# A change to a kernel

A Trainium2 kernel in raw Bass. Each change is traced through the code before it is run; then its result is given, and at the end why.

## The inputs

From the reference program:

~~~python
kernel_name = 'mk_metaformer_d2_conv_nchw256_r4_e6bd26'
~~~

The reference program's inputs, by name, type and shape:

~~~text
x: float32 [8, 64, 32, 32]
L0_conv_Wq: float32 [128, 64]
L0_conv_bq: float32 [128]
L0_conv_Wk: float32 [16, 64]
L0_conv_bk: float32 [16]
L0_conv_Wv: float32 [16, 64]
L0_conv_bv: float32 [16]
L0_conv_Wout: float32 [64, 128]
L0_conv_bout: float32 [64]
L0_ffn_Wr: float32 [64, 8]
L0_ffn_br: float32 [8]
L0_ffn_W1: float32 [8, 64, 128]
L0_ffn_b1: float32 [8, 128]
L0_ffn_W2: float32 [8, 128, 64]
L0_ffn_b2: float32 [8, 64]
L0_ffn_gamma: float32 [64]
L0_ffn_beta: float32 [64]
L1_conv_weight: float32 [64, 64, 3, 3]
L1_ffn_gate_w: float32 [64, 8]
L1_ffn_gate_b: float32 [8]
L1_ffn_W1: float32 [8, 64, 128]
L1_ffn_b1: float32 [8, 128]
L1_ffn_W2: float32 [8, 128, 64]
L1_ffn_b2: float32 [8, 64]
~~~

## The kernel

This version passes the check below. Parts that the changes do not touch are left out, as marked.

~~~python
from contextlib import ExitStack
import numpy as np
import concourse.bass as bass
from concourse import mybir
F32 = mybir.dt.float32
F32R = mybir.dt.float32r
I32 = mybir.dt.int32
ALU = mybir.AluOpType
ACT = mybir.ActivationFunctionType
X = mybir.AxisListType.X
B, C, H, W = 8, 64, 32, 32
S = H * W
P = 128
TILES = S // P
PAIRS = B // 2
HEADS, KD = 8, 16
E, F = 8, 128
UNITS = 4 * PAIRS
UT_ = 2
HALF = S // 2
# ... lines 21 to 23 left out
K_ID, K_CEN, K_IC, K_HEAD, K_REV, K_PAIR, K_HL = 0, 128, 256, 512, 520, 528, 530
# ... lines 25 to 27 left out
class Steps:
    def __init__(self, eng, sem, base):
        self.eng, self.sem, self.base, self.n = eng, sem, base, 0
    def done(self, instruction):
        instruction.then_inc(self.sem, 1)
        self.n += 1
    def wait(self):
        self.eng.wait_ge(self.sem, self.base + self.n)
def ge(eng, sem, value):
    if not isinstance(value, int) or value > 0:
        eng.wait_ge(sem, value)
# ... lines 39 to 52 left out
    vec=(
        "a_normalise+1 b_probs f_gated9-1 b_first f_gated10-1 b_second b_weights f_gated11-1 a_sum+2 f_gated12-1 "
        "f_gated13-1 a_ss0+2 f_gated14-1 f_gated15-1 a_zn+2 b_residual+1 b_centre+1 f_gated0 f_gated1 b_ss+1 "
        "a_residual+2 f_gated2 f_gated3 b_normalise+1 f_gated4 a_centre+2 f_gated5 f_gated6 a_ss1+2 b_logits+1 "
        "f_gated7 f_gated8"
    ).split(),
# ... lines 59 to 65 left out
ATTENTION_PLAN = dict(
    pool=(
        "qnorm0 rstd2_2-1 qnorm1 ulo2-1 rstd2_3-1 rstd1_0+1 ulo3-1 rstd1_1+1 rstd2_0 qnorm2 ulo0 rstd2_1 qnorm3 "
        "ulo1"
    ).split(),
    pe=(
# ... lines 72 to 78 stand in the diff
        "sum_squares2_1 query_sum3 key_max+1 normalise2_1 query_max1+1 query_sum0+1 key_norm+1 sum_squares2_2 "
        "query_sum1+1 pick_context+1 normalise2_2 block_diagonal+1 set_layer0+1 set_layer1-1 set_conv "
        "sum_squares2_3 sum_squares1_0+2 query_max2+1 normalise2_3 sum_squares1_1+2 normalise1_0+2 set_bq+2 "
        "query_sum2+1"
    ).split(),
    act=(
# ... lines 85 to 91 stand in the diff
def parts_of(plan):
    for token in plan:
        name = token.rstrip("0123456789").rstrip("+-") if "+" in token or "-" in token else token
# ... lines 95 to 99 left out
def periods(eng, plan, parts):
    def image_exists(name, b, ahead):
        return 0 <= b + ahead < B
    assert sorted(parts) == sorted(name for name, _ in parts_of(plan))
    for b in range(-MOST_AHEAD, MOST_AHEAD):
        period(b, b % 2, plan, parts, image_exists)
    with eng.Fori(0, (B - 2 * MOST_AHEAD) // 2) as i:
        for par in range(2):
            period(eng.snap(2 * i + (MOST_AHEAD + par)), par, plan, parts, lambda name, b, ahead: True)
    for b in range(B - MOST_AHEAD, B + MOST_AHEAD):
        period(b, b % 2, plan, parts, image_exists)
def pair_periods(name, parts):
    parts, plan = dict(parts), ATTENTION_PLAN[name]
    assert sorted(parts) == sorted(name for name, _ in parts_of(plan))
    for p in range(-MOST_AHEAD, PAIRS + MOST_AHEAD):
        period(p, p % 2, plan, parts,
               lambda name, p, ahead: p + ahead == 0 or 0 < p + ahead < PAIRS and not name.startswith("set_"))
def largest(vec, steps, p, n, vals, rev, m, eq, rank, q, onehot):
    wide = [p, n, E]
    steps.wait()
    steps.done(vec.tensor_reduce(m, vals, X, ALU.max))
    steps.wait()
    if n == 1:
        steps.done(vec.scalar_tensor_tensor(rank, vals, m, rev.unsqueeze(1), ALU.is_equal, ALU.mult))
    else:
        steps.done(vec.tensor_tensor(eq, vals, m.unsqueeze(2).broadcast_to(wide), ALU.is_equal))
        steps.wait()
        steps.done(vec.tensor_tensor(rank, eq, rev.unsqueeze(1).broadcast_to(wide), ALU.mult))
    steps.wait()
    steps.done(vec.tensor_reduce(q, rank, X, ALU.max))
    steps.wait()
    steps.done(vec.tensor_tensor(onehot, rank, q.unsqueeze(2).broadcast_to(wide), ALU.is_equal))
def without(vec, steps, rest, first, probs):
    steps.wait()
    steps.done(vec.scalar_tensor_tensor(rest, first, -2.0, probs, ALU.mult, ALU.add))
def build(nc, x, consts, wqb, bq2, wkv, bkv, wout, bout2, wr, br, w1a, b1a, w2ta, b2ta, gammab, betab,
          wconv, wcs, gw, gbb, w1b, b1b, w2b, b2b, selb, out):
    ctx = ExitStack()
    with ctx:
        def sb(name, shape, dt=F32):
            return ctx.enter_context(nc.sbuf_tensor(name, shape, dt))
# ... lines 141 to 144 left out
        K = sb("K", [P, K_N])
        ident = K[:, K_ID:K_ID + P]
        cen = K[:, K_CEN:K_CEN + P]
        ic = K[:, K_IC:K_IC + 256]
# ... lines 149 to 154 left out
        ones = sb("ones", [E, P])
# ... lines 156 to 168 left out
        W1A = sb("W1A", [P, E, 2, F], F32R)
        B1A = sb("B1A", [F, E])
        HB = sb("HB", [F, 2, HALF])
# ... lines 172 to 178 stand in the diff
        WC = sb("WC", [P, 3, 5, C], F32R)
        WCS = W1stage[:, 0:5, :].rearrange("p a n -> p (a n)")[:, 0:C * TAPS]
        CSCALE = sb("CSCALE", [P, 1])
# ... lines 182 to 193 left out
        XC = sb("XC", [P, PAIRS, S])
        T = sb("T", [P, B, TILES, C])
        U = sb("U", [P, B, TILES, C])
        UTR = sb("UTR", [P, B, S], F32R)
        XR = T[:, :, :, :].rearrange("p (q i) t c -> p q (i t c)", i=2)
        usum = sb("usum", [P, B, 4])
# ... lines 200 to 205 left out
        KV = sb("KV", [C, S])
# ... lines 207 to 215 left out
        QS = sb("QS", [P, 2, 512])
# ... lines 217 to 219 left out
        SQ2 = sb("SQ2", [P, 2, 4, C])
# ... lines 221 to 224 left out
        pow_half = sb("pow_half", [P, 2 * TILES])
        u8 = sb("u8", [P, E])
        R = sb("R", [E, 32, E])
# ... lines 228 to 240 stand in the diff
        W2S = sb("W2S", [F, 2, C])
        HA = XC[:, 0:2, :]
        ZA, SQA, ZN, ZG = (tiles(XN[:, k // 2, (k % 2) * HALF:(k % 2 + 1) * HALF]) for k in range(4))
# ... lines 244 to 252 left out
        CV = sb("CV", [P, HALF])
# ... lines 254 to 269 left out
        ZC = QS[:, 1, :]
        OUT = W1stage[0:C, :, :].rearrange("p a n -> p (a n)")
        ps = ctx.enter_context(nc.psum_tensor("ps", [P, 8, HALF], F32))
        s = {name: sem(name) for name in (
            "ld_const", "ld_x0", "ld_x", "ld_att", "ld_ffn0", "ld_conv", "ld_ffn1", "ld_w1b", "ld_sel", "memsets", "set_dve", "set_w2",
            "set_woc", "set_bo", "set_wocev", "set_w2ev", "set_b2ev",
            "x", "centred", "sq1", "ss1", "var1", "rstd1", "xn_tok", "xnT", "xn", "kv_ps", "kv", "kmax", "kexp",
# ... lines 277 to 283 stand in the diff
            "b_elo", "b_eT", "b_et", "b_gate", "b_lg", "b_exp", "b_top", "b_cw", "b_cwT", "b_cwt",
            "f_h", "f_gelu", "f_cw", "f_hg", "f_start", "f_w2", "f_out", "f_stored",
        )}
        block = ctx.enter_context(nc.Block())
# ... lines 288 to 293 stand in the diff
            return ap.bitcast(F32)
        SET_BQ, SET_BO, SET_W1A, SET_SIGNS, SET_CONV, SET_W1B, SET_F1 = 3, 5, 7, 9, 11, 13, 20
        LD_ATT, LD_FFN0, LD_FFN1 = 6 * 16, 8 * 16, 5 * 16
        @block.sync
        def _(sp):
# ... lines 299 to 305 left out
            for dst, src in ((WR[:, :], wr), (BR[:, :], br), (W1stage[:, :, :], w1a), (B1A[:, :], b1a),
                             (W2TA[:, :, :], w2ta), (B2TA[:, :], b2ta), (GAMMA[:, :], gammab), (BETA[:, :], betab)):
                sp.dma_start(dst, src).then_inc(s["ld_ffn0"], 16)
# ... lines 309 to 316 left out
            with sp.Fori(0, B) as b:
                sp.wait_ge(s["f_out"], b + 1)
                sp.dma_start(out[bass.ds(b, 1), :, :].rearrange("a c n -> c (a n)"), OUT).then_inc(s["f_stored"], 16)
            sp.wait_ge(s["f_stored"], 16 * B)
        @block.gpsimd
        def _(pool):
            for tile, value in ((pow_half[:, :], -0.5), (ones[:, :], 1.0), (f32(ones_r[:, :]), 1.0),
# ... lines 324 to 329 left out
                def part(p, par):
                    cols = slice(h * TILES, (h + 1) * TILES)
                    rstd(var1[:, cols], rstd1_[:, cols], TILES, 2 * p + h + 1, "var1", "rstd1")
                return part
            def qnorm(g):
                def part(p, par):
                    n = 4 * p + g
                    pool.wait_ge(s["rqsum"], n + 1)
                    q = QS[:, n % 2, :].rearrange("p (g d) -> p g d", d=KD)
                    pool.tensor_tensor(q, q, rqsum[:, n % 2, :].unsqueeze(2).broadcast_to([P, 32, KD]), ALU.mult)\
                        .then_inc(s["qnorm"], 1)
                return part
            def rstd2_(g):
                def part(p, par):
                    n = 4 * p + g
                    rstd(var2[:, n % 2, :], rstd2[:, n % 2, :], 4, n + 1, "var2", "rstd2")
                return part
            def ulo(g):
                def part(p, par):
                    n, k = 4 * p + g, g % 2
                    pool.wait_ge(s["uhi"], n + 1)
                    hi = f32(US[:, k, :, 0, :]).rearrange("p (j b) c -> p b j c", b=2)
                    lo = US[:, k, :, 1, :].rearrange("p (j b) c -> p b j c", b=2)
                    for i in range(2):
                        ins = pool.tensor_tensor(lo[:, i], U[:, 2 * p + i, UT_ * g:UT_ * g + UT_, :], hi[:, i],
                                                 ALU.subtract)
                    ins.then_inc(s["ulo"], 1)
                return part
            pool.wait_ge(s["memsets"], 1)
            pair_periods("pool", [(f"rstd1_{h}", rstd1(h)) for h in range(2)]
                         + [(f"{name}{g}", part(g)) for g in range(4)
# ... lines 361 to 374 stand in the diff
                rstd(varB[:, :], rstdB[:, :], TILES, b + 1, "b_var", "b_rstd")
            periods(pool, PLAN["pool"], dict(
                [("a_rstd0", a_rstd(0)), ("a_rstd1", a_rstd(1)), ("b_rstd", b_rstd)]))
        @block.tensor
        def _(pe):
            mm = pe.matmul
            def centre(h):
                def part(p, par):
# ... lines 383 to 387 left out
                    for t in range(4 * h, 4 * h + 4):
                        ins = mm(SA[:, t * P:(t + 1) * P], XC[:, p, t * P:(t + 1) * P], cen, start=True, stop=True)
                    ins.then_inc(s["centred"], 1)
                return part
            def xn_to_channels(h):
                def part(p, par):
                    pe.wait_ge(s["xn_tok"], 2 * p + h + 1)
                    for t in range(4 * h, 4 * h + 4):
                        ins = pe.transpose(SA[:, t * P:(t + 1) * P], XNT[:, t, :], ident)
                    ins.then_inc(s["xnT"], 1)
                return part
            def keys_values(h):
                def part(p, par):
                    pe.wait_ge(s["xn"], 2 * p + h + 1)
                    if p == 0:
                        pe.wait_ge(s["ld_att"], LD_ATT)
                    mm(ps[0:C, h, :], WKV[:, :], XN[:, p % 2, h * HALF:(h + 1) * HALF], start=True, stop=True)\
                        .then_inc(s["kv_ps"], 1)
                return part
            def kv_to_tokens(p, par):
                pe.wait_ge(s["kexp"], p + 1)
                for t in range(TILES):
                    ins = pe.transpose(SA[:, t * C:(t + 1) * C], KV[:, t * P:(t + 1) * P], ident[0:C, 0:C])
                ins.then_inc(s["kvT_ps"], 1)
            def context(p, par):
                pe.wait_ge(s["kvT"], p + 1)
                for t in range(TILES):
                    ins = mm(ps[0:32, 1, 0:32], KVT[:, t, 0:32], KVT[:, t, 32:64], start=(t == 0), stop=(t == TILES - 1))
                ins.then_inc(s["ctx"], 1)
            def context_turned(p, par):
# ... lines 418 to 420 left out
            def context_out(p, par):
# ... lines 422 to 428 left out
            def queries(g):
                def part(p, par):
# ... lines 431 to 437 left out
                    if n >= 2:
                        pe.wait_ge(s["qsub"], n - 1)
# ... lines 440 to 447 left out
                def part(p, par):
                    n = 4 * p + g
                    pe.wait_ge(s["qnorm"], n + 1)
                    if n >= 1:
                        pe.wait_ge(s["qT"], n)
                    for r in range(4):
                        ins = pe.transpose(ps[:, QT_BANK, r * P:(r + 1) * P], QS[:, n % 2, r * P:(r + 1) * P], ident)
                    ins.then_inc(s["qT_ps"], 1)
                return part
            def residual(g):
                def part(p, par):
# ... lines 459 to 465 left out
                    mm(a, ones_r[:, :], BOR, start=True, stop=False, skip_group_check=True)
                    for j in range(UT_):
                        t = UT_ * g + j
                        ins = mm(a[:, j * 256:(j + 1) * 256], XC[:, p, t * P:(t + 1) * P], ic, start=False, stop=False,
# ... lines 470 to 472 left out
            def attend(g):
                def part(p, par):
# ... lines 475 to 478 left out
                    for r in range(4):
                        ins = mm(a[:, r * P:(r + 1) * P], QT[:, n % 2, r, :], M[:, p % 2, r % 2, :],
# ... lines 481 to 483 left out
            def u_to_channels(g):
                def part(p, par):
# ... lines 486 to 489 left out
                    for r in range(4):
                        ins = pe.transpose(ps[:, UT_BANK, r * P:(r + 1) * P].bitcast(F32R),
# ... lines 492 to 494 left out
            def set_outputs(p, par):
                pe.wait_ge(s["ld_const"], 16)
# ... lines 497 to 503 stand in the diff
                            ("context_out", context_out)]
# ... lines 505 to 517 stand in the diff
            rp.done(mm(r_ps[0:E, 0:E], u8[:, :], WR[:, :], start=True, stop=True))
            pe.wait_ge(s["router_dve"], RD_P1)
            rp.done(mm(r_ps[0:E, 0:E], ones[:, 0:E], R[:, 1, :], start=True, stop=True))
            pe.wait_ge(s["router_dve"], RD_D2)
            rp.done(mm(ps[:, UT_BANK, 0:4 * B], ones[:, :], D2[:, :, :].rearrange("p b k -> p (b k)"),
                       start=True, stop=True))
            pe.wait_ge(s["router_dve"], RD_WD)
# ... lines 525 to 551 stand in the diff
            def a_z_turned(b, par):
                pe.wait_ge(s["a_zc"], b + 1)
                for j in range(4):
                    ins = pe.transpose(ps[:, A_BANK, j * P:(j + 1) * P], ZC[:, j * P:(j + 1) * P], ident)
                ins.then_inc(s["a_zT"], 1)
            def a_vT(h):
                def part(b, par):
                    pe.wait_ge(s["a_vlo"], b + 1)
                    ge(pe, s["a_img"], 2 * b + h)
                    for j in range(4):
                        ins = pe.transpose(ps[:, V_BANK, j * P:(j + 1) * P].bitcast(F32R),
                                           VS[:, 4 * h + j].rearrange("p k c -> p (k c)"), ident_r[:, :])
                    ins.then_inc(s["a_vT"], 1)
                return part
            def b_conv(k):
                def part(b, par):
                    if k == 0:
                        pe.wait_ge(s["a_img"], 2 * b + 2)
                        ge(pe, s["b_cwt"], 2 * b)
                    for r in range(2 * k, 2 * k + 2):
                        for dx in range(3):
                            ins = mm(ps[:, B_BANK, :],
# ... lines 574 to 579 left out
            def b_to_tokens(b, par):
                pe.wait_ge(s["b_cv"], b + 1)
                for j in range(4):
                    ins = pe.transpose(ps[:, B_BANK, j * P:(j + 1) * P], CV[:, j * P:(j + 1) * P], ident)
                ins.then_inc(s["b_cvT"], 1)
            def b_to_channels(h):
                def part(b, par):
                    pe.wait_ge(s["b_elo"], b + 1)
                    if h == 1:
                        pe.wait_ge(s["b_et"], 2 * b + 1)
                    for j in range(4):
                        ins = pe.transpose(ps[:, B_BANK, j * P:(j + 1) * P].bitcast(F32R),
                                           ES[:, 2 * j + h].rearrange("p k c -> p (k c)"), ident_r[:, :])
                    ins.then_inc(s["b_eT"], 1)
# ... lines 594 to 601 left out
                def part(b, par):
                    pe.wait_ge(s["b_cw"], 2 * (b + 1))
                    if h == 1:
                        pe.wait_ge(s["b_cwt"], 2 * b + 1)
                    for j in range(4):
                        ins = pe.transpose(ps[0:32, B_BANK, j * P:(j + 1) * P].bitcast(F32R),
                                           CWS[:, 4 * h + j].rearrange("p k e -> p (k e)"), ident_r[:, :])
                    ins.then_inc(s["b_cwT"], 1)
# ... lines 610 to 613 left out
                def part(b, par):
                    if m == 0:
                        pe.wait_ge(s["b_cwt"], 2 * (b + 1))
                    ge(pe, s["f_gelu"], 16 * b + m - 1)
                    for w in range(2):
                        ins = mm(ps[:, H_BANK[m % 2], :], W1B[:, e, w, :], ET[:, par, c * HALF:(c + 1) * HALF],
                                 start=(w == 0), stop=(w == 1))
                    ins.then_inc(s["f_h"], 1)
# ... lines 622 to 624 left out
                def part(b, par):
                    ge(pe, s["f_hg"], 16 * b + m - 1)
                    mm(ps[:, CW_BANK[m % 2], :], SEL[:, e, :], CWT[:, par, c * HALF:(c + 1) * HALF],
                       start=True, stop=True).then_inc(s["f_cw"], 1)
# ... lines 629 to 639 left out
                def part(b, par):
                    pe.wait_ge(s["f_hg"], 16 * b + 2 * e + 2)
                    for c in range(2):
                        ins = mm(acc[c * C:(c + 1) * C, :], W2B[:, e, :], HG[:, (2 * e + c) % 4, :],
                                 start=False, stop=(e == E - 1), skip_group_check=True)
                    ins.then_inc(s["f_w2"], 1)
# ... lines 646 to 659 left out
        def _(vec):
            vr = vec.tensor_reduce
            tt = vec.tensor_tensor
            st = steps_of(vec, s["set_dve"])
            def split(hi, lo, whole):
                st.done(vec.tensor_copy(hi, whole))
                st.wait()
                st.done(tt(lo, whole, f32(hi), ALU.subtract))
            def bias_rows(rows, src):
# ... lines 669 to 671 left out
                st.wait()
# ... lines 673 to 683 left out
            def set_layer0(p, par):
                vec.wait_ge(s["ld_ffn0"], LD_FFN0)
                split(W1A[:, :, 0, :], W1A[:, :, 1, :], W1stage[:, :, :])
                assert st.n == SET_W1A
            def set_conv(p, par):
                vec.wait_ge(s["ld_conv"], 16)
                st.done(vec.tensor_scalar(WCstage, WCstage, 0.0, 2.0, ALU.is_gt, ALU.mult))
                st.wait()
# ... lines 692 to 697 left out
                st.wait()
                st.done(vec.tensor_scalar(CSCALE[:, :], CSCALE[:, :], 1.0 / (C * TAPS), None, ALU.mult))
                assert st.n == SET_CONV
            def set_layer1(p, par):
# ... lines 702 to 707 left out
                st.wait()
                vec.wait_ge(s["memsets"], 5)
                st.done(vec.tensor_scalar(B2lo[:, :], B2lo[:, :], hlmask[:, 1:2], None, ALU.mult))
                st.wait()
# ... lines 712 to 716 left out
            def variance(ss, var, eps, k, ss_sem, var_sem):
                vec.wait_ge(s[ss_sem], k)
                vec.tensor_scalar(var, ss, 1.0 / C, eps, ALU.mult, ALU.add).then_inc(s[var_sem], 1)
            def order_rows(h):
                def part(p, par):
                    vec.wait_ge(s["ld_x0" if p == 0 else "ld_x"], 16)
                    vec.tensor_copy(XC[:, p, h * HALF:(h + 1) * HALF].rearrange("p (y x) -> p y x", x=W),
                                    XR[:, p, :].rearrange("p (y h x) -> p h y x", h=2, x=W)[:, h])\
                        .then_inc(s["x"], 1)
                return part
            def sum_squares1(h):
                def part(p, par):
                    vec.wait_ge(s["sq1"], 2 * p + h + 1)
                    cols = slice(h * TILES, (h + 1) * TILES)
                    vr(ss1[:, cols], SQ1[:, 4 * h:4 * h + 4, :].rearrange("p t (b c) -> p (t b) c", b=2), X, ALU.add)\
                        .then_inc(s["ss1"], 1)
                    variance(ss1[:, cols], var1[:, cols], LN_C_EPS, 2 * p + h + 1, "ss1", "var1")
                return part
            def normalise1(h):
                def part(p, par):
                    vec.wait_ge(s["rstd1"], 2 * p + h + 1)
                    tt(XNT[:, 4 * h:4 * h + 4, :].rearrange("p t (b c) -> p (t b) c", b=2), tiles(ps[:, h, :]),
                       rstd1_[:, h * TILES:(h + 1) * TILES].unsqueeze(2).broadcast_to([P, TILES, C]), ALU.mult)\
                        .then_inc(s["xn_tok"], 1)
                return part
            def key_max(p, par):
                vec.wait_ge(s["kv"], 2 * p + 2)
                vr(nkmax[:, :], KV[0:32, :], X, ALU.max, negate=True).then_inc(s["kmax"], 1)
            def key_norm(p, par):
# ... lines 746 to 748 left out
                vec.tensor_scalar(r01[:, :], pairmask, rksum[:, 0:1], None, ALU.mult).then_inc(s["rk"], 1)
            def pick_context(p, par):
# ... lines 751 to 753 left out
                vec.tensor_scalar(Z[:, :, :], own[0], r01[:, 0:1], None, ALU.mult).then_inc(s["z"], 1)
# ... lines 755 to 763 left out
            def query_max(g):
                def part(p, par):
# ... lines 766 to 773 left out
                    tt(QS[:, n % 2, :].rearrange("p (g d) -> p g d", d=KD), q,
                       qmax[:, :].unsqueeze(2).broadcast_to([P, 32, KD]), ALU.subtract).then_inc(s["qsub"], 1)
                return part
            def query_sum(g):
                def part(p, par):
                    n = 4 * p + g
                    vec.wait_ge(s["qexp"], n + 1)
                    ge(vec, s["rqsum"], n)
                    vr(qsum[:, :], QS[:, n % 2, :].rearrange("p (g d) -> p g d", d=KD), X, ALU.add)\
                        .then_inc(s["qsum"], 1)
                    vec.wait_ge(s["qsum"], n + 1)
                    vec.reciprocal(rqsum[:, n % 2, :], qsum[:, :]).then_inc(s["rqsum"], 1)
                return part
            def sum_squares2(g):
                def part(p, par):
                    n = 4 * p + g
                    vec.wait_ge(s["sq2"], n + 1)
                    vr(ss2[:, n % 2, :], SQ2[:, n % 2], X, ALU.add).then_inc(s["ss2"], 1)
                    variance(ss2[:, n % 2, :], var2[:, n % 2, :], LN_T_EPS, n + 1, "ss2", "var2")
                return part
            def normalise2(g):
                def part(p, par):
# ... lines 796 to 807 left out
                    vec.tensor_copy(US[:, k, :, 0, :].rearrange("p (j b) c -> p b j c", b=2),
                                    U[:, 2 * p:2 * p + 2, UT_ * g:UT_ * g + UT_, :]).then_inc(s["uhi"], 1)
# ... lines 810 to 820 left out
            vec.wait_ge(s["uT"], UNITS)
            rd.done(vr(u8[:, :], usum[:, :, :], X, ALU.add))
            assert rd.n == RD_U8
            vec.wait_ge(s["router_pe"], 1)
            rd.done(vec.scalar_tensor_tensor(R[:, 0, :], ps[0:E, QT_BANK, 0:E], 1.0 / S, BR[:, :], ALU.mult, ALU.add))
            def softmax(src, dst, m, a_step):
                rd.wait()
                rd.done(vr(RV[:, m], R[:, src, :], X, ALU.max, negate=True))
                vec.wait_ge(s["router_act"], a_step)
                rd.done(vec.reciprocal(RV[:, m + 2], RV[:, m + 1]))
                rd.wait()
# ... lines 832 to 834 left out
            vec.wait_ge(s["router_pe"], 2)
            rd.done(vec.tensor_scalar(R[:, 3, :], ps[0:E, QT_BANK, 0:E], float(S), CAPACITY, ALU.mult, ALU.max))
            rd.done(vec.tensor_scalar(R[:, 5, :], ps[0:E, QT_BANK, 0:E], float(S), CAPACITY, ALU.mult, ALU.is_gt))
            rd.wait()
            rd.done(vec.reciprocal(R[:, 4, :], R[:, 3, :]))
            rd.wait()
            rd.done(vec.tensor_scalar(R[:, 4, :], R[:, 4, :], CAPACITY, -1.0, ALU.mult, ALU.add))
            rd.wait()
            rd.done(tt(R[:, 4, :], R[:, 4, :], R[:, 5, :], ALU.mult))
            rd.wait()
            rd.done(vec.scalar_tensor_tensor(R[:, 6, :], R[:, 4, :], 1.0, R[:, 1, :], ALU.add, ALU.mult))
# ... lines 846 to 851 left out
            rd.wait()
            rd.done(tt(RV[:, 10], RV[:, 6], RV[:, 7], ALU.subtract))
            assert rd.n == RD_DIFF, rd.n
            vec.wait_ge(s["router_act"], 3)
            rd.done(vec.tensor_scalar(RV[:, 9], RV[:, 8], 1.0, None, ALU.add))
            rd.wait()
            rd.done(vec.reciprocal(vals[:, 0:1], RV[:, 9]))
            rd.wait()
            rd.done(tt(vals[:, 1:2], RV[:, 8], vals[:, 0:1], ALU.mult))
            rd.done(vec.tensor_scalar(vals[:, 2:4], Rq[:, :, 0], -1.0, float(E), ALU.mult, ALU.add))
            rd.wait()
            rd.done(tt(D2[:, :, :], vals[:, :].unsqueeze(1).broadcast_to([E, B, 4]),
                       ident[0:E, 0:B].unsqueeze(2).broadcast_to([E, B, 4]), ALU.mult))
            assert rd.n == RD_D2, rd.n
            rd.done(vec.tensor_scalar(R[:, 11, :], R[:, 8, :], vals[:, 0:1], None, ALU.mult))
            rd.wait()
            rd.done(vec.scalar_tensor_tensor(R[:, 12, :], R[:, 10, :], vals[:, 1:2], R[:, 11, :], ALU.mult, ALU.add))
            assert rd.n == RD_WD, rd.n
            vec.wait_ge(s["router_pe"], 3)
            rd.done(vec.tensor_copy(WI[:, :, :].rearrange("p b k -> p (b k)"), ps[:, UT_BANK, 0:4 * B]))
            rd.wait()
            rd.done(vec.tensor_copy(IDX[:, :].rearrange("p (b k) -> p b k", k=2), WI[0:1, :, 2:4]))
            assert rd.n == RD_IDX, rd.n
            vec.wait_ge(s["router_pe"], 4)
# ... lines 876 to 888 stand in the diff
            def paired(bank):
                return bank.rearrange("p (j h c) -> p j h c", h=2, c=C)
            def by_pairs(tile):
                return tile.rearrange("p (h j) c -> p j h c", h=2)
            def split_tokens(whole, parts, b, hi, lo, read):
                ge(vec, s[read], 2 * b)
                vec.tensor_copy(parts[:, :, 0, :], whole[:, :, :]).then_inc(s[hi], 1)
                vec.wait_ge(s[hi], b + 1)
# ... lines 897 to 903 stand in the diff
                    vec.wait_ge(s["a_sq"], 2 * b + k + 1)
                    vr(ssA[:, :], SQA[:, :, :], X, ALU.add).then_inc(s["a_ss"], 1)
                    variance(ssA[:, :], varA[:, :], (LN_T_EPS, LN_C_EPS)[k], 2 * b + k + 1, "a_ss", "a_var")
                return part
            def a_zn(b, par):
                vec.wait_ge(s["a_rstd"], 2 * b + 1)
                tt(ZN[:, :, :], ZA[:, :, :], bcast(rstdA[:, :]), ALU.mult).then_inc(s["a_zn"], 1)
                vec.wait_ge(s["a_zn"], b + 1)
                tt(ZG, ZN, GAMMA[:, :].unsqueeze(1).broadcast_to([P, TILES, C]), ALU.mult).then_inc(s["a_zg"], 1)
            def a_residual(b, par):
                vec.wait_ge(s["a_zg"], b + 1)
                vec.wait_ge(s["t_beta"], b + 1)
                tt(TA[:, :, :], image(T, b), ZG[:, :, :], ALU.add).then_inc(s["a_t"], 1)
            def a_centre(b, par):
                vec.wait_ge(s["a_t"], b + 1)
                vr(sumA[:, :], TA[:, :, :], X, ALU.add).then_inc(s["a_sum"], 1)
                vec.wait_ge(s["a_sum"], b + 1)
                vec.scalar_tensor_tensor(XA[:, :, :], bcast(sumA[:, :]), -1.0 / C, TA[:, :, :], ALU.mult, ALU.add)\
                    .then_inc(s["a_xc"], 1)
            def a_normalise(b, par):
                vec.wait_ge(s["a_rstd"], 2 * b + 2)
                tt(V[:, :, :], XA[:, :, :], bcast(rstdA[:, :]), ALU.mult).then_inc(s["a_v"], 1)
                vec.wait_ge(s["a_v"], b + 1)
                split_tokens(V, VS, b, "a_vhi", "a_vlo", "a_vT")
            def b_residual(b, par):
                vec.wait_ge(s["b_cvT"], b + 1)
                tt(TF[:, par], by_pairs(TA[:, :, :]), paired(ps[:, B_BANK, :]), ALU.add).then_inc(s["b_t"], 1)
            def b_centre(b, par):
                vec.wait_ge(s["b_t"], b + 1)
                vr(sumB[:, :], TF[:, par].rearrange("p j h c -> p (j h) c"), X, ALU.add).then_inc(s["b_sum"], 1)
                vec.wait_ge(s["b_sum"], b + 1)
                vec.scalar_tensor_tensor(XB[:, :, :], bcast(sumB[:, :]), -1.0 / C,
                                         TF[:, par].rearrange("p j h c -> p (j h) c"), ALU.mult, ALU.add)\
                    .then_inc(s["b_xc"], 1)
            def b_sum_squares(b, par):
                vec.wait_ge(s["b_sq"], b + 1)
                vr(ssB[:, :], SQB[:, :, :], X, ALU.add).then_inc(s["b_ss"], 1)
                variance(ssB[:, :], varB[:, :], LN_T_EPS, b + 1, "b_ss", "b_var")
            def b_normalise(b, par):
                vec.wait_ge(s["b_rstd"], b + 1)
                tt(EN[:, :, :], XB[:, :, :], bcast(rstdB[:, :]), ALU.mult).then_inc(s["b_en"], 1)
                vec.wait_ge(s["b_en"], b + 1)
                split_tokens(EN, ES, b, "b_ehi", "b_elo", "b_eT")
            def b_logits(b, par):
# ... lines 948 to 951 left out
                steps.wait()
                steps.done(tt(G[:, 0], G[:, 0], parts[:, 1], ALU.add))
                steps.wait()
                steps.done(vr(gv[:, 0, :], G[:, 0], X, ALU.max))
                steps.wait()
                steps.done(tt(G[:, 1], G[:, 0], gv[:, 0, :].unsqueeze(2).broadcast_to([P, TILES, E]), ALU.subtract))
            def b_probs(b, par):
# ... lines 959 to 961 left out
                steps.wait()
                steps.done(vec.reciprocal(gv[:, 2, :], gv[:, 1, :]))
                steps.wait()
# ... lines 965 to 972 left out
            def b_weights(b, par):
                steps = steps_of(vec, s["b_top"], 16 * b + 14)
                steps.wait()
                steps.done(tt(G[:, 8], G[:, 5], G[:, 7], ALU.add))
                steps.wait()
                steps.done(tt(G[:, 9], G[:, 8], G[:, 2], ALU.mult))
                steps.wait()
# ... lines 980 to 983 left out
                tt(CWS[:, :, 1::2, :], cw, f32(CWS[:, :, 0::2, :]), ALU.subtract).then_inc(s["b_cw"], 1)
            def f_gated(m):
                def part(b, par):
                    vec.wait_ge(s["f_gelu"], 16 * b + m + 1)
                    vec.wait_ge(s["f_cw"], 16 * b + m + 1)
                    ge(vec, s["f_w2"], 8 * b + m // 2 - 1)
                    tt(HG[:, m % 4, :], HB[:, m % 2, :], ps[:, CW_BANK[m % 2], :], ALU.mult).then_inc(s["f_hg"], 1)
# ... lines 991 to 999 left out
        def _(act):
            av = act.activation
            def square1(h):
                def part(p, par):
                    act.wait_ge(s["centred"], 2 * p + h + 1)
                    av(SQ1[:, 4 * h:4 * h + 4, :].rearrange("p t c -> p (t c)"), ps[:, h, :], ACT.Square)\
                        .then_inc(s["sq1"], 1)
                return part
            def channels1(h):
                def part(p, par):
                    act.wait_ge(s["xnT"], 2 * p + h + 1)
                    if p >= 2:
                        act.wait_ge(s["q_ps"], 4 * (p - 2) + 2 * h + 2)
                    av(XN[:, p % 2, h * HALF:(h + 1) * HALF], ps[:, h, :], ACT.Copy).then_inc(s["xn"], 1)
                return part
            def keys_values(h):
                def part(p, par):
                    act.wait_ge(s["kv_ps"], 2 * p + h + 1)
                    if p >= 1:
                        act.wait_ge(s["kvT_ps"], p)
                    av(KV[:, h * HALF:(h + 1) * HALF], ps[0:C, h, :], ACT.Identity, bias=BKV[:, 0:1])\
                        .then_inc(s["kv"], 1)
# ... lines 1022 to 1026 left out
            def tokens_kv(p, par):
                act.wait_ge(s["kvT_ps"], p + 1)
                av(KVT[:, :, :].rearrange("p t c -> p (t c)"), SA[:, 0:TILES * C], ACT.Copy).then_inc(s["kvT"], 1)
            def outputs(p, par):
# ... lines 1031 to 1033 left out
                av(M[:, p % 2].rearrange("p i n -> p (i n)"), ps[:, 1, 0:2 * P], ACT.Copy).then_inc(s["m"], 1)
            def query_exp(g):
                def part(p, par):
                    n = 4 * p + g
                    act.wait_ge(s["qsub"], n + 1)
                    av(QS[:, n % 2, :], QS[:, n % 2, :], ACT.Exp).then_inc(s["qexp"], 1)
                return part
            def query_channels(g):
                def part(p, par):
                    n = 4 * p + g
                    act.wait_ge(s["qT_ps"], n + 1)
                    if n >= 2:
                        act.wait_ge(s["att"], n - 1)
                    av(QT[:, n % 2].rearrange("p r n -> p (r n)"), ps[:, QT_BANK, :], ACT.Copy).then_inc(s["qT"], 1)
                return part
            def residual(g):
                def part(p, par):
# ... lines 1051 to 1055 left out
                    av(SQ2[:, k], ps[:, AT_BANK[k], :].rearrange("p (r x c) -> p r x c", x=2, c=C)[:, :, 1, :],
                       ACT.Square).then_inc(s["sq2"], 1)
                    for i in range(2):
                        ins = av(T[:, 2 * p + i, UT_ * g:UT_ * g + UT_, :], a[:, :, i, 0, :], ACT.Copy)
                    ins.then_inc(s["t_res"], 1)
                return part
            def u_channels(g):
                def part(p, par):
                    n = 4 * p + g
                    act.wait_ge(s["uT_ps"], n + 1)
                    src = ps[:, UT_BANK, :].rearrange("p (j b n) -> p j b n", j=UT_, b=2)
                    for i in range(2):
                        ins = av(UTR[:, 2 * p + i, UT_ * g * P:UT_ * (g + 1) * P].rearrange("p (j n) -> p j n", n=P),
                                 src[:, :, i, :], ACT.Copy, accum_out=usum[:, 2 * p + i, g:g + 1])
                    ins.then_inc(s["uT"], 1)
                return part
# ... lines 1072 to 1086 stand in the diff
            av(R[:, 7, :], R[:, 6, :], ACT.Exp, bias=RV[:, 3], accum_out=RV[:, 4]).then_inc(s["router_act"], 1)
            act.wait_ge(s["router_dve"], RD_DIFF)
            av(RV[:, 8], RV[:, 10], ACT.Exp, scale=-1.0).then_inc(s["router_act"], 1)
            av(gelu_table[:, :], R[:, 1, 0:1], ACT.Gelu)
            def a_select(b, par):
                ge(act, s["a_z_ps"], b)
# ... lines 1093 to 1113 stand in the diff
                    av(SQA[:, :, :], (ZA, XA)[k][:, :, :], ACT.Square).then_inc(s["a_sq"], 1)
                return part
            def a_image(h):
                def part(b, par):
                    act.wait_ge(s["a_vT"], 2 * b + h + 1)
                    if h == 0:
                        ge(act, s["b_conv"], b - 1)
                    av(VP[:, par, h + 1:h + H:2, 1:W + 1],
                       ps[:, V_BANK, :].rearrange("p (y x) -> p y x", x=W), ACT.Copy).then_inc(s["a_img"], 1)
                return part
            def b_scale(b, par):
                act.wait_ge(s["b_conv"], b + 1)
                av(CV[:, :], ps[:, B_BANK, :], ACT.Copy, scale=CSCALE[:, 0:1]).then_inc(s["b_cv"], 1)
            def b_square(b, par):
                act.wait_ge(s["b_xc"], b + 1)
                av(SQB[:, :, :], XB[:, :, :], ACT.Square).then_inc(s["b_sq"], 1)
            def b_channels(h):
                def part(b, par):
                    act.wait_ge(s["b_eT"], 2 * b + h + 1)
                    av(ET[:, par, h * HALF:(h + 1) * HALF], ps[:, B_BANK, :], ACT.Copy).then_inc(s["b_et"], 1)
                return part
            def b_exp(b, par):
                act.wait_ge(s["b_lg"], 4 * b + 4)
                av(G[:, 1], G[:, 1], ACT.Exp).then_inc(s["b_exp"], 1)
            def b_gates_out(h):
                def part(b, par):
                    act.wait_ge(s["b_cwT"], 2 * b + h + 1)
                    av(CWT[:, par, h * HALF:(h + 1) * HALF], ps[0:32, B_BANK, :], ACT.Copy)\
                        .then_inc(s["b_cwt"], 1)
                return part
            def f_gelu(m):
                def part(b, par):
                    act.wait_ge(s["f_h"], 16 * b + m + 1)
                    ge(act, s["f_hg"], 16 * b + m - 1)
                    av(HB[:, m % 2, :], ps[:, H_BANK[m % 2], :], ACT.Gelu, bias=B1B[:, m // 2:m // 2 + 1])\
                        .then_inc(s["f_gelu"], 1)
                return part
            def f_result(b, par):
                act.wait_ge(s["f_w2"], 8 * b + 8)
                ge(act, s["f_stored"], 16 * b)
                for h in range(2):
                    ins = av(OUT.rearrange("p (y h x) -> p h y x", h=2, x=W)[:, h],
                             ps[h * C:(h + 1) * C, ACC_BANK, :].rearrange("p (y x) -> p y x", x=W), ACT.Copy)
                ins.then_inc(s["f_out"], 1)
            act.wait_ge(s["set_w2ev"], 1)
            act.wait_ge(s["router_dve"], RD_IDX)
            periods(act, PLAN["act"], dict(
                [(f"f_gelu{m}", f_gelu(m)) for m in range(SLOTS)]
                    + [("f_result", f_result), ("a_z_copy", a_z_copy)]
                    + [("a_select", a_select)]
                    + [(f"a_hidden{n}", a_gelu(n)) for n in range(4)]
# ... lines 1165 to 1170 left out
RD_MAX2 = 12
RD_DIFF = RD_MAX2 + 2 + 4 + 1 + 4 + 1
RD_D2 = RD_DIFF + 5
# ... lines 1174 to 1181 stand in the diff
    c = eye - np.float32(1.0 / C)
    k[:, K_ID:K_ID + P] = np.eye(P)
    for i in range(2):
# ... lines 1185 to 1197 left out
def kernel(**inputs):
# ... lines 1199 to 1220 left out
    arrays = dict(
        x=a["x"].reshape(B, C, S), consts=k, wqb=wqb, bq2=bq2, wkv=wkv, bkv=bkv, wout=a["L0_conv_Wout"],
# ... lines 1223 to 1239 left out
~~~

## The check

Each version is built for the chip and then run in the instruction-level simulator with its race detector on. The run must end, and the outputs must be finite and agree with the reference within bounds. A version can fail by a data race, a semaphore race, a deadlock, NaN or inf, wrong values, a read of memory that it has not written, or a refusal by the build. The simulator fills memory that was never written with NaN and refuses most reads of bytes that still belong to an earlier tile. The race detector takes semaphore waits and drains, with what follows from them, as order. Queue order serves between TensorE's matmuls and transposes, except in the row-tile case below; on another engine it does not order a compute instruction's write after an earlier compute instruction's read, whatever the distance. It also counts as data races, when nothing orders them, two engines on one PSUM bank and 32-partition quadrant, reads included; two matmuls from different row tiles of one tiling mode into one bank and quadrant; and two Pool instructions in which different Q7 cores both read or both write the same 16 partitions, the cores being counted from each operand's start partition. A wait on an engine's compute instruction covers its earlier compute instructions. Most reads of SBUF or PSUM bytes last written under another tensor's name are refused, padding included.

## Change 1, to the kernel above

~~~diff
--- before.py
+++ after.py
@@ -72,7 +72,7 @@
         "set_outputs+1 residual0 attend0 q_to_channels1 residual1 u_to_channels2-1 xn_to_channels0+1 attend1 "
         "queries0+1 xn_to_channels1+1 u_to_channels3-1 keys_values0+1 q_to_channels2 keys_values1+1 residual2 "
         "attend2 queries1+1 u_to_channels0 q_to_channels3 residual3 kv_to_tokens+1 queries2+1 context+1 "
-        "queries3+1 context_turned+1 attend3 centre0+2 context_out+1 u_to_channels1 q_to_channels0+1 centre1+2"
+        "queries3+1 context_turned+1 set_second-3 attend3 centre0+2 context_out+1 u_to_channels1 q_to_channels0+1 centre1+2"
     ).split(),
     vec=(
         "sum_squares2_0 normalise1_1+1 query_max3 order_rows0+2 normalise2_0 set_bo+1 order_rows1+2 query_max0+1 "
@@ -85,7 +85,7 @@
         "channels1_1+1 query_channels2 keys_values0+1 keys_values1+1 u_channels3-1 residual2 query_exp0+1 "
         "key_exp+1 query_channels3 query_exp1+1 tokens_kv+1 set_outputs+1 square1_0+2 u_channels0 residual3 "
         "outputs+1 u_channels1 query_channels0+1 square1_1+2 query_exp2+1 residual0+1 query_channels1+1 "
-        "channels1_0+2 u_channels2 residual1+1 query_exp3+1"
+        "channels1_0+2 u_channels2 residual1+1 set_second-3 query_exp3+1"
     ).split(),
 )
 MOST_AHEAD = 2
@@ -172,7 +172,7 @@
         W2TA = HB[0:C, :, :].rearrange("p a (e f) -> p (a e) f", f=F)
         W2A = sb("W2A", [F, E, C])
         B2TA = sb("B2TA", [C, E])
-        B2A = sb("B2A", [E, C])
+        B2A = sb("B2A", [E, 2, C])
         GAMMA = sb("GAMMA", [P, C])
         BETA = sb("BETA", [P, C])
         WCstage = W1stage[:, 0:5, :].rearrange("p a n -> p (a n)")[:, 0:TAPS * C].rearrange("p (t c) -> p t c", c=C)
@@ -228,13 +228,11 @@
         RV = sb("RV", [E, 16, 1])
         Rq = sb("Rq", [E, 2, 1])
         vals = sb("vals", [E, 4])
-        D1 = KV[0:E, 0:B * C].rearrange("p (b c) -> p b c", c=C)
         D2 = sb("D2", [E, B, 4])
         wdT = sb("wdT", [E, E])
-        b2row = sb("b2row", [E, C])
+        B2C = sb("B2C", [P, B])
         WI = sb("WI", [P, B, 4])
         IDX = sb("IDX", [1, B * 2], I32)
-        B2A_b = SQ2[:, :, :, :].rearrange("p k r c -> p (k r) c")
         gelu_table = sb("gelu_table", [E, 1])
         W1S = sb("W1S", [P, 2, 2, F], F32R)
         B1S = sb("B1S", [F, 2])
@@ -277,7 +275,7 @@
             "rk", "kvT_ps", "kvT", "ctx", "z", "ctxT", "bd", "m_ps", "m",
             "q_ps", "qmax", "qsub", "qexp", "qsum", "rqsum", "qnorm", "qT_ps", "qT", "at_open", "att", "t_res", "sq2",
             "ss2", "var2", "rstd2", "u", "uhi", "ulo", "uT_ps", "uT",
-            "router_dve", "router_pe", "router_act", "u_biased", "t_beta",
+            "router_dve", "router_pe", "router_act", "t_beta",
             "a_sel", "a_h", "a_gelu", "a_z_ps", "a_zc", "a_zT", "a_z", "a_sq", "a_ss", "a_var", "a_rstd", "a_zn", "a_zg", "a_t",
             "a_sum", "a_xc", "a_v", "a_vhi", "a_vlo", "a_vT", "a_img",
             "b_conv", "b_cv", "b_cvT", "b_t", "b_sum", "b_xc", "b_sq", "b_ss", "b_var", "b_rstd", "b_en", "b_ehi",
@@ -288,6 +286,10 @@
         SA = ps[:, 0:2, :].rearrange("p a n -> p (a n)")
         Q_BANK, QT_BANK, AT_BANK, UT_BANK = (2, 3), 4, (5, 6), 7
         A_BANK, B_BANK, V_BANK, H_BANK, CW_BANK, ACC_BANK = 0, 1, 2, (3, 4), (5, 6), 7
+        def early(b):
+            return isinstance(b, int) and b < MOST_AHEAD
+        def a_bank(n, b):
+            return (H_BANK + CW_BANK)[n] if early(b) else A_BANK
         def image(tile, b):
             return tile[:, bass.ds(b, 1), :, :].rearrange("p a t c -> p (a t) c")
         def f32(ap):
@@ -361,14 +363,10 @@
                             for name, part in (("qnorm", qnorm), ("rstd2_", rstd2_), ("ulo", ulo))])
             pool.wait_ge(s["ld_ffn0"], LD_FFN0)
             pool.wait_ge(s["t_res"], UNITS)
+            pool.wait_ge(s["router_dve"], RD_IDX)
             with pool.Fori(0, B) as b:
                 pool.tensor_tensor(image(T, b), image(T, b), BETA[:, :].unsqueeze(1).broadcast_to([P, TILES, C]),
                                    ALU.add).then_inc(s["t_beta"], 1)
-            pool.wait_ge(s["router_dve"], RD_B2)
-            with pool.Fori(0, B) as b:
-                pool.tensor_tensor(image(U, b), image(U, b),
-                                   B2A_b[:, bass.ds(b, 1), :].broadcast_to([P, TILES, C]),
-                                   ALU.add).then_inc(s["u_biased"], 1)
             def a_rstd(k):
                 return lambda b, par: rstd(varA[:, :], rstdA[:, :], TILES, 2 * b + k + 1, "a_var", "a_rstd")
             def b_rstd(b, par):
@@ -497,7 +495,14 @@
                 pe.wait_ge(s["ld_att"], LD_ATT)
                 mm(ps[:, 6, 0:P], WOUT[:, :], ic[0:C, 0:P], start=True, stop=True).then_inc(s["set_woc"], 1)
                 mm(ps[0:C, 7, 0:P], BOUT2[:, :], ic[0:C, 0:P], start=True, stop=True).then_inc(s["set_bo"], 1)
-            pair_periods("pe", [("set_outputs", set_outputs)] + [(f"{name}{h}", part(h)) for h in range(2) for name, part in (
+            def set_second(p, par):
+                pe.wait_ge(s["ld_ffn0"], LD_FFN0)
+                pe.wait_ge(s["qsub"], UNITS)
+                for e in range(E):
+                    ins = mm(ps[:, Q_BANK[0], e * C:(e + 1) * C], W2TA[:, e, :], ic[0:C, C:P], start=True, stop=True)
+                ins.then_inc(s["set_w2"], 1)
+                mm(ps[0:E, Q_BANK[1], 0:C], B2TA[:, :], ic[0:C, C:P], start=True, stop=True).then_inc(s["set_w2"], 1)
+            pair_periods("pe", [("set_second", set_second), ("set_outputs", set_outputs)] + [(f"{name}{h}", part(h)) for h in range(2) for name, part in (
                                     ("centre", centre), ("xn_to_channels", xn_to_channels),
                                     ("keys_values", keys_values))]
                          + [("kv_to_tokens", kv_to_tokens), ("context", context), ("context_turned", context_turned),
@@ -505,13 +510,7 @@
                          + [(f"{name}{g}", part(g)) for g in range(4) for name, part in (
                              ("queries", queries), ("q_to_channels", q_to_channels), ("residual", residual),
                              ("attend", attend), ("u_to_channels", u_to_channels))])
-            pe.wait_ge(s["ld_ffn0"], LD_FFN0)
             pe.wait_ge(s["qT"], UNITS)
-            pe.wait_ge(s["qsub"], UNITS)
-            for e in range(E):
-                ins = mm(ps[:, Q_BANK[0], e * C:(e + 1) * C], W2TA[:, e, :], ic[0:C, C:P], start=True, stop=True)
-            ins.then_inc(s["set_w2"], 1)
-            mm(ps[0:E, Q_BANK[1], 0:C], B2TA[:, :], ic[0:C, C:P], start=True, stop=True).then_inc(s["set_w2"], 1)
             rp = steps_of(pe, s["router_pe"])
             r_ps = ps[:, QT_BANK, :]
             pe.wait_ge(s["router_dve"], RD_U8)
@@ -525,27 +524,30 @@
             rp.done(pe.transpose(r_ps[0:E, 0:E], R[:, 12, :], ident[0:E, 0:E]))
             pe.wait_ge(s["router_dve"], RD_WDT)
             pe.wait_ge(s["set_b2ev"], 1)
-            rp.done(mm(r_ps[0:E, 0:C], wdT[:, :], B2A[:, :], start=True, stop=True))
-            pe.wait_ge(s["router_dve"], RD_D1)
-            rp.done(mm(r_ps[:, :], ones[:, :], D1[:, :, :].rearrange("p b c -> p (b c)"), start=True, stop=True))
+            rp.done(mm(ps[:, UT_BANK, 0:B], B2A[:, :, :].rearrange("p h c -> p (h c)"), wdT[:, :], start=True, stop=True))
             def a_hidden(n):
                 def part(b, par):
                     k, c = n // 2, n % 2
-                    if n == 0:
-                        pe.wait_ge(s["a_sel"], 2 * (b + 1))
+                    if c == 0:
+                        pe.wait_ge(s["a_sel"], 4 * b + 2 * k + 1)
+                    if early(b):
+                        ge(pe, s["a_gelu"], 4 * (b - 1) + n + 1)
+                    elif n == 0:
                         ge(pe, s["a_z"], b)
                     else:
                         pe.wait_ge(s["a_gelu"], 4 * b + n)
                     for w in range(2):
-                        ins = mm(ps[:, A_BANK, :], W1S[:, k, w, :],
+                        ins = mm(ps[:, a_bank(n, b), :], W1S[:, k, w, :],
                                  UTR[:, bass.ds(b, 1), c * HALF:(c + 1) * HALF].rearrange("p a n -> p (a n)"),
                                  start=(w == 0), stop=(w == 1))
                     ins.then_inc(s["a_h"], 1)
                 return part
             def a_output(b, par):
-                pe.wait_ge(s["a_gelu"], 4 * b + 4)
+                ge(pe, s["a_z"], b)
                 for k in range(2):
+                    pe.wait_ge(s["a_sel"], 4 * b + 2 * k + 2)
                     for c in range(2):
+                        pe.wait_ge(s["a_gelu"], 4 * b + 2 * k + c + 1)
                         ins = mm(ps[c * C:(c + 1) * C, A_BANK, :], W2S[:, k, :], HA[:, k, c * HALF:(c + 1) * HALF],
                                  start=(k == 0), stop=(k == 1), skip_group_check=True)
                 ins.then_inc(s["a_z_ps"], 1)
@@ -876,13 +878,7 @@
             rd.done(vec.tensor_copy(wdT[:, :], ps[0:E, QT_BANK, 0:E]))
             assert rd.n == RD_WDT, rd.n
             vec.wait_ge(s["router_pe"], 5)
-            rd.done(vec.tensor_copy(b2row[:, :], ps[0:E, QT_BANK, 0:C]))
-            rd.wait()
-            rd.done(tt(D1[:, :, :], b2row[:, :].unsqueeze(1).broadcast_to([E, B, C]),
-                       ident[0:E, 0:B].unsqueeze(2).broadcast_to([E, B, C]), ALU.mult))
-            assert rd.n == RD_D1, rd.n
-            vec.wait_ge(s["router_pe"], 6)
-            rd.done(vec.tensor_copy(B2A_b[:, :, :].rearrange("p b c -> p (b c)"), ps[:, QT_BANK, :]))
+            rd.done(vec.tensor_copy(B2C[:, :], ps[:, UT_BANK, 0:B]))
             assert rd.n == RD_B2, rd.n
             def bcast(col):
                 return col.unsqueeze(2).broadcast_to([P, TILES, C])
@@ -897,7 +893,6 @@
                 tt(parts[:, :, 1, :], whole[:, :, :], f32(parts[:, :, 0, :]), ALU.subtract).then_inc(s[lo], 1)
             def a_sum(b, par):
                 vec.wait_ge(s["a_zT"], b + 1)
-                vec.wait_ge(s["u_biased"], b + 1)
                 tt(by_pairs(ZA), paired(ps[:, A_BANK, :]), by_pairs(image(U, b)), ALU.add).then_inc(s["a_z"], 1)
             def a_sum_squares(k):
                 def part(b, par):
@@ -1072,15 +1067,18 @@
             def set_outputs(p, par):
                 act.wait_ge(s["set_woc"], 1)
                 av(WOC[:, :], ps[:, 6, 0:P], ACT.Copy).then_inc(s["set_wocev"], 1)
-            pair_periods("act", [("set_outputs", set_outputs)] + [(f"{name}{h}", part(h)) for h in range(2) for name, part in (
+            def set_second(p, par):
+                act.wait_ge(s["set_w2"], 2)
+                av(W2A[:, :, :].rearrange("p e c -> p (e c)"), ps[:, Q_BANK[0], :], ACT.Copy).then_inc(s["set_w2ev"], 1)
+                for h in range(2):
+                    ins = av(B2A[:, h, :], ps[0:E, Q_BANK[1], 0:C], ACT.Copy)
+                ins.then_inc(s["set_b2ev"], 1)
+            pair_periods("act", [("set_second", set_second), ("set_outputs", set_outputs)] + [(f"{name}{h}", part(h)) for h in range(2) for name, part in (
                                      ("square1_", square1), ("channels1_", channels1), ("keys_values", keys_values))]
                          + [("key_exp", key_exp), ("tokens_kv", tokens_kv), ("outputs", outputs)]
                          + [(f"{name}{g}", part(g)) for g in range(4) for name, part in (
                              ("query_exp", query_exp), ("query_channels", query_channels), ("residual", residual),
                              ("u_channels", u_channels))])
-            act.wait_ge(s["set_w2"], 2)
-            av(W2A[:, :, :].rearrange("p e c -> p (e c)"), ps[:, Q_BANK[0], :], ACT.Copy).then_inc(s["set_w2ev"], 1)
-            av(B2A[:, :], ps[0:E, Q_BANK[1], 0:C], ACT.Copy).then_inc(s["set_b2ev"], 1)
             act.wait_ge(s["router_dve"], RD_MAX1)
             av(R[:, 1, :], R[:, 0, :], ACT.Exp, bias=RV[:, 0], accum_out=RV[:, 1]).then_inc(s["router_act"], 1)
             act.wait_ge(s["router_dve"], RD_MAX2)
@@ -1093,21 +1091,24 @@
                 for k in range(2):
                     e = act.value_load(IDX[0:1, bass.ds(2 * b + k, 1)], min_val=0, max_val=E - 1)
                     av(W1S[:, k], f32(W1A[:, bass.ds(e, 1), :, :]).rearrange("p a k f -> p (a k) f"), ACT.Copy)
-                    av(B1S[:, k:k + 1], B1A[:, bass.ds(e, 1)], ACT.Copy)
+                    av(B1S[:, k:k + 1], B1A[:, bass.ds(e, 1)], ACT.Copy).then_inc(s["a_sel"], 1)
                     av(W2S[:, k, :], W2A[:, bass.ds(e, 1), :].rearrange("p a c -> p (a c)"), ACT.Copy,
                        scale=WI[:, bass.ds(b, 1), k:k + 1].rearrange("p a k -> p (a k)")).then_inc(s["a_sel"], 1)
             def a_gelu(n):
                 def part(b, par):
                     k, c = n // 2, n % 2
                     if n == 0:
-                        act.wait_ge(s["a_sel"], 2 * (b + 1))
+                        act.wait_ge(s["a_sel"], 4 * (b + 1))
                     act.wait_ge(s["a_h"], 4 * b + n + 1)
-                    av(HA[:, k, c * HALF:(c + 1) * HALF], ps[:, A_BANK, :], ACT.Gelu, bias=B1S[:, k:k + 1])\
+                    av(HA[:, k, c * HALF:(c + 1) * HALF], ps[:, a_bank(n, b), :], ACT.Gelu, bias=B1S[:, k:k + 1])\
                         .then_inc(s["a_gelu"], 1)
                 return part
             def a_z_copy(b, par):
                 act.wait_ge(s["a_z_ps"], b + 1)
-                av(ZC, ps[:, A_BANK, :], ACT.Copy).then_inc(s["a_zc"], 1)
+                if early(b):
+                    act.wait_ge(s["router_dve"], RD_B2)
+                bias = B2C[:, bass.ds(b, 1)]
+                av(ZC, ps[:, A_BANK, :], ACT.Identity, bias=bias).then_inc(s["a_zc"], 1)
             def a_square(k):
                 def part(b, par):
                     act.wait_ge(s[("a_z", "a_xc")[k]], b + 1)
@@ -1174,8 +1175,7 @@
 RD_WD = RD_D2 + 2
 RD_IDX = RD_WD + 2
 RD_WDT = RD_IDX + 1
-RD_D1 = RD_WDT + 2
-RD_B2 = RD_D1 + 1
+RD_B2 = RD_WDT + 1
 def constants():
     k = np.zeros((P, K_N), np.float32)
     eye = np.eye(C, dtype=np.float32)
~~~

### Trace

1. Hunks in order.
 - PE and ACT plans: each gains `set_second-3`.
 - B2A: becomes `[E, 2, C]`.
 - Buffers: `D1` (on KV), `b2row` and `B2A_b` (on SQ2) go; `B2C [P, B]` arrives.
 - Semaphore `u_biased` goes.
 - `early` and `a_bank` arrive: banks 3, 4, 5, 6 for images 0 and 1.
 - Pool: waits for RD_IDX before the BETA loop; the U bias loop goes.
 - PE: second-layer setup moves into the periods; the router's fifth matmul writes bank 7; the sixth goes; `a_hidden` and `a_output` waits change.
 - Vector: B2C copy; `u_biased` wait goes.
 - ACT: evacuation moves; `a_sel` counts 4 per image; `a_z_copy` becomes Identity with a bias.
 - Constants: RD_D1 goes; RD_B2 = RD_WDT + 1.

2. Does `set_second-3` run exactly once? `pair_periods` runs p = -2..5 and accepts a `set_` part only where p + ahead == 0, so p = 3 on both engines. Stripping the token leaves `set_second`, which both part lists contain. Once each.

3. Can PE stall there? It sits after `queries3+1` (pair 4, absent) and before `attend3` of pair 3. It waits `qsub >= 16`. In the same PE period `q_to_channels3` precedes it and waits `qnorm` 16, which already follows qsub 16, so that wait adds nothing. `ld_ffn0` depends on loads that Vector's `set_layer0+1` needed in period -1. PE passes.

4. Can ACT stall? In ACT's period 3 `u_channels2` precedes `set_second` and needs `u_to_channels2-1`, in PE period 4. PE gets there without `set_w2ev` or `set_b2ev`; its only printed `set_b2ev` wait is in the router. `residual3` needs `attend3`, behind PE's non-blocking setup. No cycle appears.

5. Banks 2 and 3 in the setup: the last users are the queries of pair 3. qsub 16 follows Vector's reads. ACT reads after `set_w2` reaches 2. No query comes later. W2TA lives in HB; `f_gelu` on ACT overwrites HB only after ACT's own `set_w2ev` wait, which follows the set_w2 wait. Ordered.

6. B2A: ACT writes both halves and increments on the last; PE waits `set_b2ev >= 1`, and that covers the first copy. The matmul has lhsT `[8, 128]`, rhs wdT `[8, 8]`, output `[128, 8]` in bank 7. Value: out[h*64+c, b] = sum over e of B2A[e, c] * wdT[e, b], the transpose of the former `wdT.T @ B2A`. ZC has partitions c-half*64 + channel (`ps[c * C:(c + 1) * C...]`), so repeating the bias in both halves matches. The sum z + bias + U equals the earlier z + (U + bias). Both operands are F32 and legal.

7. Router counts: the PE steps are u8, R row, D2, transpose, B2 = 5. Vector waits 5, then copies B2C: RD_WDT + 1 = RD_B2. Bank 7 was last read by Vector for WI, before RD_IDX; PE has waited RD_WDT. Both bank 7 matmuls have K=8 at row 0. The counts agree.

8. B2C on ACT: written whole by Vector under its own name. `a_z_copy` waits RD_B2 for images 0 and 1; later images follow on ACT's queue after that satisfied wait. Does RD_B2 need ACT beyond this point? It needs router_pe 5, which needs set_b2ev and RD_WDT, all earlier. The bias is a `[P, 1]` slice with a runtime column, like the existing `scale=WI[...]`. Space: +256 (B2A) - 256 (b2row) + 32 bytes, negligible.

9. `a_sel`: image b gets 4b+1 (W1S and B1S, k=0), 4b+2 (W2S 0), 4b+3, 4b+4. `a_hidden` at n=0 waits 4b+1 and at n=2 waits 4b+3. The wait on B1S's copy covers W1S's earlier one. `a_output` waits 4b+2 and 4b+4. `a_gelu(0)` waits 4(b+1). For b=0: 1, 3; 2, 4; 4. For b=7: 29, 31; 30, 32; 32. Overwriting W1S, W2S and HA for the next image still follows `a_z_ps >= b`, after all reads of image b-1.

10. Early banks, b=0. Bank 3: ACT read it in set_second, before a_sel. Bank 4: Vector's wdT copy, covered by PE's RD_WDT wait. Banks 5 and 6: attention readers on ACT precede a_sel, and on Vector precede RD_WDT. b=1: `ge(a_gelu, n+1)` means gelu n of image 0 has read bank 3 + n. b=2: bank 0 with `a_z >= 2`, then a_gelu 9, 10, 11. The loop starts at b=2 with a-parts ahead, so its runtime images are never 0 or 1, and both engines choose alike.

11. Bank 0 in `a_output`: `a_z >= b` now stands before it. b=0: the attention readers are covered as above. b=1: `a_z >= 1` covers Vector's `a_sum` read, and ACT's ZC read precedes it via a_zc, a_zT. Each matmul waits a_gelu 4b+2k+c+1, the matching HA half.

12. Can FFN image 0 hit banks 3..6 while ACT still reads image 1's hidden values? The first `f_h` waits `b_cwt >= 2`. That needs Vector's `b_weights` of image 0 in period 0, after Vector's `a_sum+2` for image 1 in period -1, which needed all four gelus. `f_cw` has no b_cwt wait of its own; the PE plan is left out, but it reads CWT and so already had to follow that wait. Separated.

13. Bank 7 as accumulator: does its first write follow Vector's B2C read? `f_start`'s lines are left out; PE passes `a_z_turned(0)`, waiting on a_zc, which follows RD_B2, well before FFN work in the visible plan.

14. Removed Pool work: `u_biased` gave order for U. U's remaining readers and writers are Vector and Pool's `ulo`; `uT >= 16` on Vector covers them through PE. Pool's BETA loop keeps `t_res` and `ld_ffn0`, gains RD_IDX, and reports `t_beta`, which `a_residual` waits for. RD_IDX needs nothing from that loop. The waits taken from PE's tail (ld_ffn0, qsub) are met earlier on the same queue; `qT` stays for bank 4.

15. Weighing: no fault found. The riskiest new access is the early hidden output in banks 3..6, closed by RD_WDT, a_sel, `ge(pe, s["a_gelu"], 4 * (b - 1) + n + 1)` and the b_cwt chain. Residual risk lies in the unprinted PE plan and `f_start`. The forecast is a pass.

Verdict before the run: it passes the check (chance of passing: 86 in 100).

### Result

The version failed with a data race.

~~~text
PsumBankConflict: PSUM bank conflict (core 0): Activation READ(ps) and the earlier PE WRITE(ps) both use PSUM bank 0, partitions 0-31, and nothing orders them: the earlier instruction is PE instruction #535 and engine Activation is only synchronized with PE instructions through #532.
Prior Instruction I-1103 :  PE Matmult wait:S[a_gelu]>=11 out=[dt.float32@ps_set:[[4096, 64], [1, 512]]] in=[dt.float32@XC_set+1024:[[4096, 128], [1, 512]], dt.float32@W2S_set+64:[[128, 128], [1, 64]]] start_tensor_calc=False stop_tensor_calc=True tile_size=(128, 64) tile_position=(0, 0) 
Current Instruction I-4557 : ACT Activation wait:S[a_h]>=12 out=[dt.float32@XC_set+1536:[[4096, 128], [1, 512]]] in=[dt.float32@ps_set:[[4096, 128], [1, 512]], dt.float32@B1S_set+1:[[2, 128], [1, 1]], 1, 0] func=ActivationFunctionType.Gelu  update:S[a_gelu]++1
~~~

## Trying a fix

The message names PE matmul #535, waiting `a_gelu` >= 11: `4 * b + 2 * k + c + 1` at b=2, k=1, c=0, in `a_output`. The Activation instruction waits `a_h` >= 12, which is `a_gelu(3)` of the same image. From image 2 on, `a_bank` gives bank 0 for hidden values too, and `a_output` writes that bank. PE issues hidden 3 and then the output matmuls, whose waits of 9, 10 and 11 are met before gelu 3 has read bank 0. The change split the former wait of `4 * b + 4` by HA half, which is sound only where hidden values lie in banks 3 to 6. Every output matmul outside `early(b)` must follow all four gelus. Raising this one wait keeps the split for images 0 and 1; the other consumers in `a_hidden` wait correctly.

~~~diff
--- before.py
+++ after.py
@@ -548,5 +548,5 @@
                     pe.wait_ge(s["a_sel"], 4 * b + 2 * k + 2)
                     for c in range(2):
-                        pe.wait_ge(s["a_gelu"], 4 * b + 2 * k + c + 1)
+                        pe.wait_ge(s["a_gelu"], 4 * b + (2 * k + c + 1 if early(b) else 4))
                         ins = mm(ps[c * C:(c + 1) * C, A_BANK, :], W2S[:, k, :], HA[:, k, c * HALF:(c + 1) * HALF],
                                  start=(k == 0), stop=(k == 1), skip_group_check=True)
~~~

From image 2 on, the first output matmul waits for `4 * b + 4`, so gelu 3 has read bank 0 before it is overwritten. The fourth gelu's own wait is `a_h` from hidden 3, already issued on PE, and the kernel before the change waited for the same count in `a_output`, so no cycle arises. No semaphore total or space changes. What remains is a second fault in later FFN periods, chiefly around the unprinted PE plan and `f_start`, which seems unlikely. Chance of passing: 88 in 100.

The patched version passed the check.

The pass confirms that a wait for all four Gelus orders bank 0 from image 2 on; the patched version was not run on a chip. The patch cures the fault and adds no more order than the shared bank needs, since the first output matmul already overwrites it. Later images lose the overlap of output matmuls with remaining Gelus; images 0 and 1 keep it.

## Why change 1 failed

The deciding rule is the check's: two engines on one PSUM bank and 32-partition quadrant must be ordered. Before the change, `pe.wait_ge(s["a_gelu"], 4 * b + 4)` stood ahead of every output matmul and supplied that order. The k = 0 matmuls also carry `start=True`, so they can overwrite hidden values not yet read. The Trainium skill's PSUM page says that a chip raises `PSUM_COLLISION` and that colliding reads mostly return wrong data, so the fault is one that a chip can meet too.

The trace in hindsight. Step 11 failed. It treated bank 0 in `a_output` for b = 0 and b = 1 only, and closed on "Each matmul waits a_gelu 4b+2k+c+1, the matching HA half." That shows that the operand HA is ready and says nothing of the output bank. `a_z >= b` covers the previous image's `a_sum` and what precedes it via a_zc, a_zT, not this image's Gelus.

Step 10 had already put image 2's hidden values in bank 0, but the trace never joined that to `a_output`. Setting the removed line `pe.wait_ge(s["a_gelu"], 4 * b + 4)` beside `return (H_BANK + CW_BANK)[n] if early(b) else A_BANK` would have shown that the old wait also freed the bank for later images.

Step 15 then wrongly found no fault and named the early banks as the riskiest access, while the later images had lost the protection.

To carry over. When one wait on a final count is split into per-operand waits, check also what it guarded at the destination: in each branch of the bank choice, the last read of the output bank must still precede the first write.
